# A change to a kernel

A Trainium2 kernel in raw Bass. Each change is traced through the code before it is run; then its result is given, and at the end why.

## The inputs

From the reference program:

~~~python
kernel_name = 'mk_gnn_resnorm_d2_gnn_r8_f32ec6'
~~~

The reference program's inputs, by name, type and shape:

~~~text
x: float32 [6250, 256]
src: int32 [106250]
dst: int32 [106250]
edge_weight1: float32 [106250, 1]
L0_gnn_mW1: float32 [513, 256]
L0_gnn_mb1: float32 [256]
L0_gnn_ln_g: float32 [256]
L0_gnn_ln_b: float32 [256]
L0_gnn_mW2: float32 [256, 256]
L0_gnn_mb2: float32 [256]
L0_gnn_uW1: float32 [512, 256]
L0_gnn_ub1: float32 [256]
L0_gnn_uW2: float32 [256, 256]
L0_gnn_ub2: float32 [256]
L1_gnn_W: float32 [256, 256]
L1_gnn_b: float32 [256]
~~~

## The kernel

This version passes the check below. Parts that the changes do not touch are left out, as marked.

~~~python
import concourse.bass as bass
from concourse import mybir
from contextlib import ExitStack
N = 6250
D = 256
E = 106250
P = 128
H = D // P
LN_EPS = 1e-5
QT = 4
TILES = -(-E // P)
CHUNKS = -(-TILES // P)
FULL = E // P
REST = E - FULL * P
NB = 125
BLOCKS = N // NB
QUADS = -(-(TILES + BLOCKS - 1) // QT)
VISITS = QUADS * QT
ROWS = N + NB
PAD = N
SUMROWS = 50 * P
TABLES = QT
PARTS = 3
# ... lines 24 to 30 stand in the diff
RING = 64
RING_QUADS = RING // QT
WIDE = 8
# ... lines 34 to 38 left out
def gnn(nc, x, src, dst, edge_w, mW1, mb1, ln_g, ln_b, mW2, mb2, uW1, ub1, uW2, ub2, W, b, out):
# ... lines 40 to 43 left out
    p_tab = nc.dram_tensor("p_tab", (ROWS, D), f32, kind="Internal").ap()
    rec_tab = nc.dram_tensor("rec_tab", (CHUNKS * P * P, 3), f32, kind="Internal").ap()
    x1_tab = nc.dram_tensor("x1_tab", (ROWS, D), f32, kind="Internal").ap()
    loc_tab = nc.dram_tensor("loc_tab", (1, VISITS * P), bf16, kind="Internal").ap()
    wgt_tab = nc.dram_tensor("wgt_tab", (PARTS, VISITS * P), bf16, kind="Internal").ap()
    sums = [nc.dram_tensor(f"sum_{r}", (SUMROWS, D), f32, kind="Internal").ap() for r in range(TABLES)]
    with ExitStack() as ctx:
        def sb(name, shape, dt=f32):
            return ctx.enter_context(nc.sbuf_tensor(name, shape, dt))
        def sem(name):
            return ctx.enter_context(nc.semaphore(name))
        ident = sb("ident", [P, P])
# ... lines 56 to 63 left out
        BIG_W = BLOCKS * PARTS * D // 2
        RING0_W = RING * D
        WORK_W = 10240
        arena = sb("arena", [P, BIG_W + RING0_W + WORK_W])
        big = arena[:, 0:BIG_W].bitcast(bf16).rearrange("p (j k d) -> p j k d", j=BLOCKS, k=PARTS)
# ... lines 69 to 74 left out
        vloc = sb("vloc", [P, VISITS])
        vtab = sb("vtab", [P, VISITS], i32)
        vblk, vslot, tslot, wslot = (vtab[32 * i:32 * i + 1, :] for i in range(4))
        esrc = sb("esrc", [P, CHUNKS * P], i32)
        ekey = sb("ekey", [P, CHUNKS * P])
# ... lines 80 to 90 left out
        def cut(shape, dt=f32, parts=P):
            n = 1
            for m in shape:
                n *= m
            words = n if dt != bf16 else n // 2
            ap = arena[:, at_[0]:at_[0] + words]
            at_[0] += words
            assert at_[0] <= at_[1], at_
            ap = ap if dt == f32 else ap.bitcast(dt)
            names = "abcd"[:len(shape)]
            ap = ap.rearrange(f"p ({' '.join(names)}) -> p {' '.join(names)}", **dict(zip(names, shape)))
            return ap[0:parts]
# ... lines 103 to 112 left out
        ends = cut([2, CHUNKS, P])
# ... lines 114 to 117 left out
        vdst = cut([VISITS])
        wrest = cut([2, VISITS])
        viota = cut([VISITS])
        viota_i = cut([VISITS]).bitcast(i32)
        VCH = -(-VISITS // P)
        locv = cut([VCH, P], bf16)
        wleft = cut([VCH, P])
# ... lines 125 to 133 stand in the diff
        b2f = cut([3, D])
# ... lines 135 to 140 stand in the diff
        agg = cut([2, D])
        col = cut([2, 2 * H, P])
        xin = cut([2, D])
# ... lines 144 to 153 left out
        wl = cut([H, D])
        region(BIG_W + RING0_W + WORK_W - 2048, 2048)
        same1 = cut([2, QT, NB])
        cut([24])
# ... lines 158 to 164 stand in the diff
        dif = sb("dif", [P, 2, QT, 2])
        sidx = sb("sidx", [P, 2, QT], i32)
        bst = sb("bst", [P, 2, QT, 6])
        mom = sb("mom", [P, 2, 5, QT])
        nwt = sb("nwt", [P, 2, 4, QT])
        tnum_i = sb("tnum_i", [P, CHUNKS], i32)
# ... lines 171 to 187 left out
        ps = ctx.enter_context(nc.psum_tensor("ps", [P, 8, 512], f32))
        PM, PZ, PP, PK = 0, 2, 4, 6
        def flat(ap):
            return ap.rearrange("p a b -> p (a b)")
        SPLIT = ((0, 112), (112, NB))
        GROUP = 10
        STORES = 32 * (BLOCKS // GROUP)
        def by_place(rows_, group):
            return rows_[group * GROUP * NB:(group + 1) * GROUP * NB, :].rearrange("(j p) d -> p j d", p=NB)
        s_const, s_constc, s_zeroed, s_pad = sem("s_const"), sem("s_constc"), sem("s_zeroed"), sem("s_pad")
        s_edges, s_weights, s_tables = sem("s_edges"), sem("s_weights"), sem("s_tables")
        s_ends, s_tile, s_prev, s_range = sem("s_ends"), sem("s_tile"), sem("s_prev"), sem("s_range")
# ... lines 200 to 207 stand in the diff
        s_down, s_flag, f_ends, f_tile, f_prev, f_range = (sem("s_down"), sem("s_flag"), sem("f_ends"), sem("f_tile"),
                                                           sem("f_prev"), sem("f_range"))
        f_seq, f_count, f_based, f_ready, f_copied, f_done, f_load, f_back = (
            sem("f_seq"), sem("f_count"), sem("f_based"), sem("f_ready"), sem("f_copied"), sem("f_done"), sem("f_load"),
            sem("f_back"))
        s_xrows, s_x1st, s_out, s_ones, s_padrows = (sem("s_xrows"), sem("s_x1st"), sem("s_out"), sem("s_ones"),
                                                     sem("s_padrows"))
        s_slots, s_esrct, s_esrc = sem("s_slots"), sem("s_esrct"), sem("s_esrc")
        s_vtr, s_wvis, s_vtab, s_late = sem("s_vtr"), sem("s_wvis"), sem("s_vtab"), sem("s_late")
        s_ring = [sem(f"s_ring{i}") for i in range(WIDE)]
# ... lines 218 to 220 left out
        e = [{n: sem(f"e{l}_{n}") for n in EDGE[l]} for l in range(2)]
        BLOCK = ["load0", "load1", "xcopy", "half", "agg", "cnt", "cols", "colev", "hmm", "hpre", "hid", "hcols", "hcolev",
                 "omm", "oadd", "res", "stat", "mom", "newt", "norm"]
        k = [{n: sem(f"b{l}_{n}") for n in BLOCK} for l in range(2)]
        s_mean, s_biased, s_shift = sem("s_mean"), sem("s_biased"), sem("s_shift")
        s_norm1 = {n: sem(f"s_norm1_{n}") for n in ("dve", "act")}
        block = ctx.enter_context(nc.Block())
        def steps(eng, n, lag, step, ahead=0, by=2, slots=2, first=4):
            lo = max(first, (lag + 3) // by * by)
            hi = (n - ahead) // by * by
            for q in range(-ahead, lo):
                step(q, q % slots)
            with eng.Fori(lo // by, hi // by) as it:
                for k_ in range(by):
                    step(it * by + k_, k_ % slots)
            for q in range(hi, n + lag):
                step(q, q % slots)
        TAIL_QUADS = QUADS - TILE_QUADS
        TAIL = TAIL_QUADS + 1
        SHARE = BLOCKS - GROUP // 2
        def whole_blocks(j):
# ... lines 242 to 248 stand in the diff
                step(q, q % 4)
            with eng.Fori(1, hi // 4) as it:
                for k_ in range(4):
# ... lines 252 to 254 left out
        def live(q, n):
            return not isinstance(q, int) or 0 <= q < n
        def half_count(q):
            return q // 2 + 1
        def later(q, n):
            return not isinstance(q, int) or q >= n
        def inverse_root(dve, v, w, sem_, at, beside=lambda i: None):
            nc.vector.tensor_scalar(w[2].bitcast(i32), v.bitcast(i32), 1, None, ALU.logical_shift_right)\
                .then_inc(sem_, 1)
            nc.vector.tensor_scalar(w[1], v, -0.5, None, ALU.mult).then_inc(sem_, 1)
# ... lines 265 to 269 left out
            for i in range(NEWTON):
                dve.wait_ge(sem_, at + 3 + 3 * i)
                nc.vector.tensor_tensor(w[2], w[3], w[3], ALU.mult).then_inc(sem_, 1)
                beside(2 + 3 * i)
                dve.wait_ge(sem_, at + 4 + 3 * i)
                nc.vector.tensor_tensor(w[0], w[2], w[1], ALU.mult).then_inc(sem_, 1)
                beside(3 + 3 * i)
                dve.wait_ge(sem_, at + 5 + 3 * i)
# ... lines 278 to 286 stand in the diff
        def tiles_down(eng):
            eng.wait_ge(s_flag, 1)
            return eng.value_load(down_i[0:1, 0:1], min_val=0, max_val=TILES)
        @block.sync
        def _(sp):
# ... lines 292 to 301 left out
            for dest, arr in ((w1, mW1[0:2 * D, :]), (w2, mW2)):
                sp.dma_start(dest[:, :, :], arr.rearrange("(k p) d -> p k d", p=P)).then_inc(s_weights, 16)
            for dest, row in ((w1cf[:, 0, :], mW1[2 * D:2 * D + 1, :]), (b1b[:, :], mb1), (b2f[:, 0, :], mb2)):
                row = row if len(row.shape) == 2 else row.rearrange("(a n) -> a n", a=1)
                sp.dma_start(dest, row.to_broadcast([P, D])).then_inc(s_weights, 16)
            for a, row in enumerate((ln_g, ln_b)):
# ... lines 308 to 345 stand in the diff
                sp.dma_start(lrow[0:NB, par, :], loc_tab[:, bass.ds(v * (QT * P), QT * P)].to_broadcast([NB, QT * P]))\
                    .then_inc(e[0][f"loc{par}"], 16)
                sp.dma_start(hott[NB:P, par, :, :].rearrange("p u n -> p (u n)"),
                             wgt_tab[:, bass.ds(v * (QT * P), QT * P)]).then_inc(e[0][f"wgt{par}"], 16)
            def store_places():
                sp.wait_ge(s_wvis, 5)
                whole = VISITS // P
                for held, row in ((locv, loc_tab[0, :]), *((wvis[:, i], wgt_tab[i, :]) for i in range(PARTS))):
                    row = row.rearrange("(v n) -> v n", n=P)
# ... lines 355 to 365 stand in the diff
            message_loop(sp, step_0)
            sp.wait_ge(e[0]["qexp"], 2 * QUADS)
            for g in range(BLOCKS // GROUP):
                for a, z in SPLIT:
# ... lines 370 to 373 left out
            for dest, row in ((ub1b, ub1), (ub2b, ub2), (blb, b)):
                sp.dma_start(dest[:, :], row.rearrange("(a n) -> a n", a=1).to_broadcast([P, D])).then_inc(s_late, 16)
            for u in range(QT):
                sp.wait_ge(e[0][f"added{u}"], 16 * TILE_QUADS)
            def load_0(q, par):
                if later(q, 2):
                    sp.wait_ge(k[0]["half"], q - 1)
                for r in range(TABLES):
                    sp.dma_start(blk[:, par, r, :], sums[r][bass.ds(q * NB, P), :]).then_inc(k[0][f"load{par}"], 16)
# ... lines 383 to 390 left out
            def load_1(q, par):
                if later(q, 2):
                    sp.wait_ge(k[1]["res"], q - 1)
                sp.dma_start(xin[:, par, :], x1_tab[bass.ds(q * NB, P), :]).then_inc(k[1][f"load{par}"], 16)
# ... lines 395 to 407 left out
        def _(pool):
            nc.gpsimd.memset(loaded[:, 0:2, CHUNKS - 1, :].bitcast(i32), PAD).then_inc(s_pad, 2)
            nc.gpsimd.memset(loaded[:, 2, CHUNKS - 1, :], 0.0).then_inc(s_pad, 1)
            nc.gpsimd.memset(zeros[:, :], 0.0).then_inc(s_zeroed, 1)
            nc.gpsimd.memset(ident[:, :], 0.0).then_inc(s_constc, 1)
# ... lines 413 to 417 left out
            nc.gpsimd.iota(trash_i[:, :], pattern=[[0, QT]], base=N, channel_multiplier=1).then_inc(s_constc, 1)
            nc.gpsimd.iota(tnum_i[:, :], pattern=[[P, CHUNKS]], base=0, channel_multiplier=1).then_inc(s_constc, 1)
# ... lines 420 to 430 left out
            nc.gpsimd.tensor_copy(identh[:, :], ident[:, :]).then_inc(s_const, 1)
            nc.gpsimd.tensor_copy(nodes[:, :], viota_i[:, 0:NB]).then_inc(s_const, 1)
            pool.wait_ge(s_const, 10)
# ... lines 434 to 439 stand in the diff
                    nc.gpsimd.tensor_copy(f_slot_i[:, :], f_pos_i[:, bass.ds(c, 1)]).then_inc(f_copied, 1)
                    nc.gpsimd.tensor_copy(f_slot[:, :], f_rec[:, bass.ds(c, 1), :].rearrange("p a d -> p (a d)"))\
                        .then_inc(f_copied, 1)
                    pool.wait_ge(f_copied, 2 * (c + 1))
                    pool.sem_inc(s_turn_pool, 1)
                    pool.indirect_dma_start(
                        out=rec_tab[:, :], out_offset=bass.IndirectOffsetOnAxis(ap=f_slot_i[:, 0:1], axis=0),
                        in_=f_slot[:, :], in_offset=None).then_inc(f_done, 16)
                place(0)
                with pool.Fori(1, W_ALL) as c:
                    pool.wait_ge(f_done, 16 * c)
                    pool.sem_inc(s_turn_pool, 1)
# ... lines 452 to 463 stand in the diff
                if g >= RING_QUADS:
                    pool.wait_ge(e[0]["silu"], 2 * (g - RING_QUADS + 1))
                for u in range(QT):
                    tile = g * QT + u
                    pool.indirect_dma_start(
                        out=ring0[:, tile % RING, :], out_offset=None, in_=p_tab[:, :],
                        in_offset=bass.IndirectOffsetOnAxis(ap=esrc[:, tile:tile + 1], axis=0))\
                        .then_inc(e[0][f"gat{g % 4}"], 16)
            def add(q, par):
                pool.wait_ge(e[0]["tot"], q + 1)
                pool.wait_ge(e[0]["sidx"], q + 1)
                for u in range(QT):
                    if q >= 1:
                        pool.wait_ge(e[0][f"added{u}"], q * 16)
                    pool.indirect_dma_start(
                        out=sums[u][:, :], in_=tot[:, par, u, :], in_offset=None,
                        out_offset=bass.IndirectOffsetOnAxis(ap=sidx[:, par, u:u + 1], axis=0),
                        compute_op=ALU.add).then_inc(e[0][f"added{u}"], 16)
            for q in range(-LAG - 1, TILE_QUADS + 2):
# ... lines 483 to 489 stand in the diff
            def copy_x(q, par):
                if later(q, 2):
                    pool.wait_ge(k[0]["cols"], q - 1)
                    pool.sem_inc(s_turn_pool, 1)
                nc.gpsimd.tensor_copy(xin[0:NB, par, :], rows[0:NB, bass.ds(q, 1), 0:D]
# ... lines 495 to 501 stand in the diff
                    pool.wait_ge(e[1]["agg"], tile - (LATER_RING - BEHIND) + 1)
                pool.indirect_dma_start(
                    out=ring[:, tile % LATER_RING, 0:D], out_offset=None, in_=x1_tab[:, :],
                    in_offset=bass.IndirectOffsetOnAxis(ap=esrc[:, tile:tile + 1], axis=0))\
                    .then_inc(s_ring[tile // QT % WIDE], 16)
            def add_bias(q, par):
                pool.wait_ge(s_mean, q + 1)
                if later(q, 2):
                    pool.wait_ge(k[1]["res"], q - 1)
                    pool.sem_inc(s_turn_pool, 1)
# ... lines 512 to 515 left out
        def _(pe):
# ... lines 517 to 524 left out
            pe.wait_ge(s_down, 2)
            nc.tensor.matmul(ps[:, PP, 0:1], onesf[:, :], down[:, CHUNKS:CHUNKS + 1], start=True, stop=True)\
                .then_inc(s_down, 1)
# ... lines 528 to 536 left out
            HV = VISITS // 2
            def sum_picks(bank, stationary, which, c, first, final):
                for v in range(2):
                    last = nc.tensor.matmul(ps[:, bank + v, 0:HV], stationary,
# ... lines 541 to 547 stand in the diff
                    pe.wait_ge(s_epart, 3)
                for i in range(2):
                    sum_picks(2, dparts[:, i, c, :], 0, c, i == 0, i == 1)
                if c == 0:
                    pe.wait_ge(s_epart, 6)
# ... lines 553 to 592 stand in the diff
                if later(q, 1):
                    pe.wait_ge(s["same"], q)
                for u in range(QT):
                    for i in range(2):
                        last = nc.tensor.matmul(ps[:, PK, u * P:(u + 1) * P],
# ... lines 598 to 617 left out
            def expand(q, par, blocks_):
                pe.wait_ge(s["hott"], q + 1)
                pe.wait_ge(s[f"wgt{par}"], half_count(q) * 16)
# ... lines 621 to 639 left out
            def step_0(q, k_):
# ... lines 641 to 650 left out
                if live(q, TILE_QUADS):
                    keys(q, par)
# ... lines 653 to 661 stand in the diff
            for kd in range(H):
                for kh in range(H):
                    last = nc.tensor.transpose(ps[:, PK, (kd * H + kh) * P:(kd * H + kh + 1) * P],
                                               wl[:, kh, kd * P:(kd + 1) * P], ident[:, :])
# ... lines 666 to 668 left out
            def columns(q, par):
# ... lines 670 to 673 left out
                for c in range(2 * H):
                    part = (xin[0:NB, par, c * P:(c + 1) * P] if c < H
# ... lines 676 to 730 left out
            pe.wait_ge(s_slots, 9)
# ... lines 732 to 767 left out
                    for u in range(QT):
                        beside(u)
# ... lines 770 to 796 stand in the diff
                ac.load([slot_reg], tslot[:, bass.ds(q, 1)])
                return ring0[:, bass.ds(ac.snap(slot_reg, min_val=0, max_val=RING - QT), QT), :]
            def silu(q, par, v, rows_):
                if v == 0:
                    ac.wait_ge(s["pre"], QT * (q + LAG) if not isinstance(q, int) else QT * min(q + LAG, QUADS))
                    if later(q, 2):
                        ac.wait_ge(s["ztr"], 2 * (q - 1))
                    ac.sem_inc(s_turn_act, 1)
# ... lines 805 to 830 left out
            def total(q, par):
                ac.wait_ge(s["ded"], q + 1)
                if later(q, 2):
                    for u in range(QT):
                        ac.wait_ge(s[f"added{u}"], (q - 1) * 16)
                    ac.sem_inc(s_turn_act, 1)
# ... lines 837 to 839 left out
            def step_0(q, k_):
                par = k_ % 2
                if live(q, TILE_QUADS):
                    rows_ = slots(q)
# ... lines 844 to 911 left out
        def _(dve):
# ... lines 913 to 942 left out
            with dve.If(tiles_down(dve) > 0):
# ... lines 944 to 958 left out
                def block_places(q):
# ... lines 960 to 969 left out
                    dve.sem_inc(f_count, 1)
# ... lines 971 to 981 left out
                dve.sem_inc(f_ready, 1)
# ... lines 983 to 988 left out
            def split(first, rest, parts, sem_):
                left = [first, *rest]
                yield nc.vector.tensor_copy(parts[0], first).then_inc(sem_, 1)
                for i in range(PARTS - 1):
                    dve.wait_ge(sem_, 2 * i + 1)
                    yield nc.vector.tensor_tensor(left[i + 1], left[i], parts[i], ALU.subtract).then_inc(sem_, 1)
                    dve.wait_ge(sem_, 2 * i + 2)
                    yield nc.vector.tensor_copy(parts[i + 1], left[i + 1]).then_inc(sem_, 1)
            def weight_rows():
                dve.wait_ge(s_weights, 16 * 9)
                yield from split(w1cf[:, 0, :], [w1cf[:, 1, :], w1cf[:, 0, :]], [w1cp[:, i, :] for i in range(PARTS)],
                                 s_wpart)
                yield from split(b2f[:, 0, :], [b2f[:, 1, :], b2f[:, 2, :]], [b2p[:, i, :] for i in range(PARTS)],
                                 s_bias)
                dve.wait_ge(s_bias, 5)
                yield nc.vector.tensor_scalar(b2f[:, 0, :], b2p[:, 0, :], ident[:, 0:1], None, ALU.mult)\
                    .then_inc(s_range, 1)
                dve.wait_ge(s_range, 3)
                yield nc.vector.scalar_tensor_tensor(out=b2f[:, 1, :], in0=b2p[:, 1, :], scalar=ident[:, 1:2],
                                                     in1=b2f[:, 0, :], op0=ALU.mult, op1=ALU.add).then_inc(s_range, 1)
                dve.wait_ge(s_range, 4)
                yield nc.vector.scalar_tensor_tensor(out=b2r[:, :], in0=b2p[:, 2, :], scalar=ident[:, 2:3],
                                                     in1=b2f[:, 1, :], op0=ALU.mult, op1=ALU.add).then_inc(s_bias, 1)
            weights_ = weight_rows()
            HV = VISITS // 2
            def edge_parts():
# ... lines 1015 to 1018 left out
                nc.vector.tensor_tensor(dparts[:, 1], dval, dparts[:, 0], ALU.subtract).then_inc(s_epart, 1)
                nc.vector.tensor_tensor(wleft[:, :, :], wval, wparts[:, 0], ALU.subtract).then_inc(s_epart, 1)
                dve.wait_ge(s_epart, 4)
# ... lines 1022 to 1028 stand in the diff
                    .then_inc(s_pick, 1)
                dve.wait_ge(s_pick, 2 * c + 1)
                nc.vector.scalar_tensor_tensor(out=pickh[:, c % 2, 0, :], in0=viota[:, :], scalar=first_v[:, c:c + 1],
                                               in1=pickh[:, c % 2, 1, :], op0=ALU.is_ge, op1=ALU.subtract)\
# ... lines 1033 to 1055 stand in the diff
                dve.wait_ge(s_visit, 2)
                yield nc.vector.tensor_scalar(pick[:, 0, :], vloc[:, :], 0.0, None, ALU.is_ge).then_inc(s_visit, 1)
                dve.wait_ge(s_visit, 3)
                yield nc.vector.scalar_tensor_tensor(out=pick[:, 1, :], in0=vloc[:, :], scalar=float(NB),
                                                     in1=pick[:, 0, :], op0=ALU.is_lt, op1=ALU.mult)\
                    .then_inc(s_visit, 1)
                dve.wait_ge(s_visit, 4)
# ... lines 1063 to 1070 stand in the diff
                yield nc.vector.tensor_copy(ekeyh[:, 0, :], ekey[:, :]).then_inc(s_esrc, 1)
                dve.wait_ge(s_esrc, 3)
                yield nc.vector.tensor_tensor(ekeyh[:, 1, :], ekey[:, :], ekeyh[:, 0, :], ALU.subtract)\
                    .then_inc(s_esrc, 1)
# ... lines 1075 to 1083 stand in the diff
                yield nc.vector.tensor_tensor(wvis[:, 2], wleft[:, :, :], wvis[:, 1], ALU.subtract).then_inc(s_wvis, 1)
                dve.wait_ge(s_blk, 2)
                yield nc.vector.tensor_tensor(viota[:, :], viota[:, :], vdst[:, :], ALU.subtract).then_inc(s_slots, 1)
                dve.wait_ge(s_slots, 1)
                yield nc.vector.tensor_scalar(wrest[:, 0, :], viota[:, :], 1.0 / RING, (RING - 1) / (2.0 * RING),
                                              ALU.mult, ALU.subtract).then_inc(s_slots, 1)
                dve.wait_ge(s_slots, 2)
                yield nc.vector.tensor_scalar(wrest[:, 0, :], wrest[:, 0, :], ROUND, None, ALU.add).then_inc(s_slots, 1)
                dve.wait_ge(s_slots, 3)
                yield nc.vector.tensor_scalar(wrest[:, 0, :], wrest[:, 0, :], ROUND, None, ALU.subtract)\
                    .then_inc(s_slots, 1)
                dve.wait_ge(s_slots, 4)
                yield nc.vector.scalar_tensor_tensor(out=vslot[:, :], in0=wrest[32:33, 0, :], scalar=float(-RING),
                                                     in1=viota[32:33, :], op0=ALU.mult, op1=ALU.add)\
                    .then_inc(s_slots, 1)
                dve.wait_ge(s_slots, 5)
                yield nc.vector.tensor_scalar(wrest[:, 0, :], viota[:, :], 1.0 / LATER_RING,
                                              (LATER_RING - 1) / (2.0 * LATER_RING), ALU.mult, ALU.subtract)\
                    .then_inc(s_slots, 1)
                dve.wait_ge(s_slots, 6)
                yield nc.vector.tensor_scalar(wrest[:, 0, :], wrest[:, 0, :], ROUND, None, ALU.add).then_inc(s_slots, 1)
                dve.wait_ge(s_slots, 7)
                yield nc.vector.tensor_scalar(wrest[:, 0, :], wrest[:, 0, :], ROUND, None, ALU.subtract)\
                    .then_inc(s_slots, 1)
                dve.wait_ge(s_slots, 8)
                yield nc.vector.scalar_tensor_tensor(out=wslot[:, :], in0=wrest[96:97, 0, :], scalar=float(-LATER_RING),
# ... lines 1110 to 1137 stand in the diff
                if later(q, 2):
                    dve.wait_ge(s["keyt"], q - 1)
                    dve.wait_ge(s["sidx"], q - 1)
                    dve.sem_inc(s_turn_dve, 1)
                nc.vector.tensor_copy(key[:, par, :], ekey[:, bass.ds(q * QT, QT)])
                nc.vector.tensor_copy(keyh[:, par, :, :], ekeyh[:, :, bass.ds(q * QT, QT)]).then_inc(s["keys"], 1)
            def one_hot(v, par):
                dve.wait_ge(s[f"loc{par}"], half_count(v) * 16)
                if later(v, 2):
                    dve.wait_ge(s["qexp"], 2 * (v - 1))
                    dve.sem_inc(s_turn_dve, 1)
# ... lines 1149 to 1164 left out
            def norm(q, par, beside):
# ... lines 1166 to 1173 left out
                nc.vector.tensor_tensor(m[:, 0], bst[:, par, :, 1], bst[:, par, :, 4], ALU.subtract).then_inc(s["mom"], 1)
# ... lines 1175 to 1177 left out
                nc.vector.scalar_tensor_tensor(out=m[:, 0], in0=m[:, 0], scalar=0.25, in1=m[:, 0],
                                               op0=ALU.mult, op1=ALU.mult).then_inc(s["mom"], 1)
                dve.wait_ge(s["mom"], 7 * q + 3)
                nc.vector.tensor_scalar(m[:, 2], m[:, 2], 1.0 / D, LN_EPS, ALU.mult, ALU.add).then_inc(s["mom"], 1)
                nc.vector.tensor_scalar(m[:, 4], m[:, 1], 0.5, None, ALU.mult).then_inc(s["mom"], 1)
# ... lines 1183 to 1190 left out
                for u in range(QT):
                    last = nc.vector.tensor_scalar(act[:, par, u, :], act[:, par, u, :], m[:, 4, u:u + 1],
                                                   nwt[:, par, 3, u:u + 1], ALU.subtract, ALU.mult)
                last.then_inc(s["norm"], 1)
# ... lines 1195 to 1201 stand in the diff
                        dve.wait_ge(s["dup"], QT * q)
                nc.vector.tensor_tensor_reduce(out=scr[:, u, :], in0=same[:, par, u, :], in1=lower[:, :],
                                               scale=1.0, scalar=0.0, op0=ALU.mult, op1=ALU.add,
                                               accum_out=dup[:, par, u:u + 1]).then_inc(s["dup"], 1)
            def sum_rows(q, par, part):
# ... lines 1207 to 1215 left out
                else:
                    if later(q, 2):
                        for u in range(QT):
                            dve.wait_ge(s[f"added{u}"], (q - 1) * 16)
                        dve.sem_inc(s_turn_dve, 1)
# ... lines 1221 to 1415 left out
~~~

## The check

Each version is built for the chip and then run in the instruction-level simulator with its race detector on. The run must end, and the outputs must be finite and agree with the reference within bounds. A version can fail by a data race, a semaphore race, a deadlock, NaN or inf, wrong values, a read of memory that it has not written, or a refusal by the build. The simulator fills memory that was never written with NaN and refuses most reads of bytes that still belong to an earlier tile.

## Change 1, to the kernel above

~~~diff
--- before.py
+++ after.py
@@ -24,7 +24,8 @@
 CW = D + 1
 ROUND = 1.5 * 2.0 ** 23
 MAGIC = 0x5F3759DF
-XSLOTS = 4
+XGROUP = 5
+PAIR = 2
 NEWTON = 3
 NEWTON_OPS = 3 + 3 * NEWTON
 TILE_QUADS = -(-TILES // QT)
@@ -125,9 +126,8 @@
         wvis = cut([PARTS, VCH, P], bf16)
         w1 = cut([2 * H, D])
         b1b = cut([D])
-        pcol = cut([2, H, P])
-        pxin = cut([XSLOTS, D], parts=NB)
-        prow = cut([2, D], parts=NB)
+        pxin = cut([2, XGROUP, D], parts=NB)
+        prow = cut([2, PAIR, D], parts=NB)
         qres = cut([2, D], parts=NB)
         w1cf = cut([2, D])
         w1cp = cut([PARTS, D], bf16)
@@ -135,6 +135,12 @@
         b2p = cut([PARTS, D], bf16)
         nextp = cut([P])
         wrap = cut([P])
+        XT0 = BIG_W - BLOCKS * H * P
+        xt = arena[:, XT0:BIG_W].rearrange("p (j h n) -> p j h n", j=BLOCKS, h=H)
+        W_PARTS = ((0, 16, 0), (16, 33, 25), (33, BLOCKS, BLOCKS))
+        for a_, z_, done_ in W_PARTS:
+            assert z_ * (PARTS * D // 2) <= XT0 + done_ * H * P
+        assert (BLOCKS - 1) * (PARTS * D // 2) <= XT0 + (BLOCKS - 1) * H * P
         region(BIG_W + RING0_W, WORK_W)
         blk = cut([2, TABLES, D])
         half = cut([2, 2, D])
@@ -158,7 +164,8 @@
         blb = cut([D])
         wt = cut([H, D])
         scr = sb("scr", [P, QT, P])
-        zeros = scr[:, 0:D // P, :].rearrange("p a n -> p (a n)")
+        zeros = scr[:, :, :].rearrange("p a n -> p (a n)")
+        ZW = QT * P
         key = sb("key", [P, 2, QT])
         keyh = sb("keyh", [P, 2, 2, QT], bf16)
         dup = sb("dup", [P, 2, QT])
@@ -200,8 +207,9 @@
         s_epart, s_blk, s_pick, s_picked, s_visit = (sem("s_epart"), sem("s_blk"), sem("s_pick"), sem("s_picked"),
                                                      sem("s_visit"))
         s_bias, s_wpart, s_wrow, s_wtr, s_wt = sem("s_bias"), sem("s_wpart"), sem("s_wrow"), sem("s_wtr"), sem("s_wt")
-        s_xload = [sem(f"s_xload{i}") for i in range(XSLOTS)]
-        s_xt, s_xtev, s_pqmm, s_prow, s_q1, s_qr, s_q2, s_q3 = (
+        s_xload = [sem(f"s_xload{i}") for i in range(2)]
+        s_qmm = sem("s_qmm")
+        s_xt, s_xtev, s_pmm, s_prow, s_q1, s_qr, s_q2, s_q3 = (
             sem("s_xt"), sem("s_xtev"), sem("s_pqmm"), sem("s_prow"), sem("s_q1"), sem("s_qr"), sem("s_q2"), sem("s_q3"))
         s_pst = [sem("s_pst0"), sem("s_pst1")]
         s_turn_pool, s_turn_dve, s_turn_act = sem("s_turn_pool"), sem("s_turn_dve"), sem("s_turn_act")
@@ -242,7 +250,7 @@
             return range(max(0, QT * j - 2), min(BLOCKS, QT * j + 2))
         assert QT * TILE_QUADS >= TILES + 1 and QT * TAIL_QUADS + 2 >= BLOCKS
         AHEAD = LAG + 2
-        PLACES_AT, WTR_AT = 28, 8
+        PICKS_AT, ESRC_AT, WTR_AT, PLACES_AT = 3, 12, 15, 40
         def message_loop(eng, step):
             hi = (TILE_QUADS - LAG) // 4 * 4
             for q in range(-AHEAD, 4):
@@ -278,9 +286,14 @@
                 nc.vector.scalar_tensor_tensor(out=w[3], in0=w[0], scalar=1.5, in1=w[3], op0=ALU.add, op1=ALU.mult)\
                     .then_inc(sem_, 1)
                 beside(4 + 3 * i)
+        ZPIECES = 5
         def zero_sums(eng, table):
-            eng.dma_start(table.rearrange("(p a) d -> p a d", p=P),
-                          zeros[:, :].unsqueeze(1).to_broadcast([P, SUMROWS // P, D])).then_inc(s_tables, 16)
+            rows_ = SUMROWS // P * D // ZW
+            whole = table.rearrange("(p a b) d -> p a (b d)", p=P, a=rows_)
+            for i in range(ZPIECES):
+                n = rows_ // ZPIECES
+                eng.dma_start(whole[:, i * n:(i + 1) * n, :], zeros[:, :].unsqueeze(1).to_broadcast([P, n, ZW]))\
+                    .then_inc(s_tables, 16)
         def visit_blocks(eng, q, regs):
             eng.load(regs, vblk[:, bass.ds(q * QT, QT)])
             return [eng.snap(reg, min_val=0, max_val=BLOCKS - 1) for reg in regs]
@@ -308,38 +321,21 @@
                 for h in range(H):
                     sp.dma_start(gb[:, h, a:a + 1], row[h * P:(h + 1) * P].rearrange("(p a) -> p a", a=1))\
                         .then_inc(s_weights, 16)
-            def zero_tables():
-                sp.wait_ge(s_zeroed, 1)
-                for t in (p_tab, x1_tab):
-                    sp.dma_start(t[N:ROWS, :], zeros[0:NB, :]).then_inc(s_padrows, 16)
-                for t in sums[0:1]:
-                    zero_sums(sp, t)
+            def load_x(g):
+                if g >= 2:
+                    sp.wait_ge(s_xt, XGROUP * (g - 1))
+                rows_ = x[g * XGROUP * NB:(g + 1) * XGROUP * NB, :].rearrange("(j p) d -> p j d", p=NB)
+                for a, z in SPLIT:
+                    sp.dma_start(pxin[a:z, g % 2, :, :], rows_[a:z]).then_inc(s_xload[g % 2], 16)
+            for g in range(2):
+                load_x(g)
+            sp.wait_ge(s_zeroed, 1)
+            for t in (p_tab, x1_tab):
+                sp.dma_start(t[N:ROWS, :], zeros[0:NB, 0:D]).then_inc(s_padrows, 16)
             with sp.If(tiles_down(sp) > 0):
                 sp.wait_ge(f_done, 16 * W_ALL)
                 sp.dma_start(f_sorted.rearrange("p (k e) -> p k e", k=CHUNKS),
                              rec_tab.rearrange("(k r e) a -> r k (e a)", r=P, e=P)).then_inc(f_load, 16)
-            def pq_step(q, k):
-                n = q + XSLOTS - 1
-                if live(n, BLOCKS):
-                    if later(n, XSLOTS):
-                        sp.wait_ge(s_xt, q)
-                    for a, z in SPLIT:
-                        sp.dma_start(pxin[a:z, (k - 1) % XSLOTS, :], x[bass.ds(n * NB + a, z - a), :])\
-                            .then_inc(s_xload[(k - 1) % XSLOTS], 16)
-                if live(q - 1, BLOCKS):
-                    o = (k - 1) % 2
-                    sp.wait_ge(s_prow, q)
-                    for a, z in SPLIT:
-                        sp.dma_start(p_tab[bass.ds((q - 1) * NB + a, z - a), :], prow[a:z, o, :])\
-                            .then_inc(s_pst[o], 16)
-                if isinstance(q, int) and q == -1:
-                    zero_tables()
-                if isinstance(q, int) and q == PLACES_AT:
-                    store_places()
-                if isinstance(q, int) and q == BLOCKS - 4:
-                    sp.wait_ge(s_vtab, 16 * 2 * (1 + PARTS))
-                    for v in range(2):
-                        place_rows(v, v)
             def place_rows(v, par):
                 if later(v, 2):
                     sp.wait_ge(e[0]["qexp"], 2 * (v - 1))
@@ -355,11 +351,29 @@
                     sp.dma_start(row[0:whole * P, :].rearrange("(c v) n -> v c n", v=P), held[:, 0:whole, :])\
                         .then_inc(s_vtab, 16)
                     sp.dma_start(row[whole * P:VISITS, :], held[0:VISITS - whole * P, whole, :]).then_inc(s_vtab, 16)
-                sp.wait_ge(s_wpart, 5)
-                sp.dma_start(big[NB:P, :, :, :].rearrange("p j k d -> p j (k d)"),
+            def weight_rows(part):
+                a, z, done = W_PARTS[part]
+                if done:
+                    sp.wait_ge(s_qmm, done)
+                sp.dma_start(big[NB:P, a:z, :, :].rearrange("p j k d -> p j (k d)"),
                              w1cp[0:PARTS, :, :].rearrange("p k d -> p (k d)").unsqueeze(1)
-                             .to_broadcast([PARTS, BLOCKS, PARTS * D])).then_inc(s_wrow, 16)
-            steps(sp, BLOCKS, 1, pq_step, ahead=XSLOTS - 1, by=XSLOTS, slots=XSLOTS, first=32)
+                             .to_broadcast([PARTS, z - a, PARTS * D])).then_inc(s_wrow, 16)
+            for i in range(BLOCKS // PAIR):
+                if PAIR * i % XGROUP < PAIR and 2 <= PAIR * i // XGROUP + 1 < BLOCKS // XGROUP:
+                    load_x(PAIR * i // XGROUP + 1)
+                if PAIR * i == PLACES_AT:
+                    store_places()
+                    sp.wait_ge(s_wpart, 5)
+                    weight_rows(0)
+                sp.wait_ge(s_prow, PAIR * (i + 1))
+                rows_ = p_tab[PAIR * i * NB:PAIR * (i + 1) * NB, :].rearrange("(j p) d -> p j d", p=NB)
+                for a, z in SPLIT:
+                    sp.dma_start(rows_[a:z], prow[a:z, i % 2, :, :]).then_inc(s_pst[i % 2], 16)
+            sp.wait_ge(s_vtab, 16 * 2 * (1 + PARTS))
+            for v in range(2):
+                place_rows(v, v)
+            for part in range(1, len(W_PARTS)):
+                weight_rows(part)
             def step_0(q, k_):
                 if live(q + LAG + 2, QUADS) and not (isinstance(q, int) and q + LAG < 0):
                     place_rows(q + LAG + 2, (k_ + LAG) % 2)
@@ -434,6 +448,9 @@
             nc.gpsimd.iota(tslot[:, 0:13 * RING_QUADS], pattern=[[0, 13], [QT, RING_QUADS]], base=0, channel_multiplier=0)\
                 .then_inc(s_constc, 1)
             pool.wait_ge(s_constc, 8)
+            pool.wait_ge(s_zeroed, 1)
+            for t in sums:
+                zero_sums(pool, t)
             with pool.If(tiles_down(pool) > 0):
                 pool.wait_ge(f_ready, 5)
                 def place(c):
@@ -452,12 +469,10 @@
                     place(c)
             pool.wait_ge(s_padrows, 16 * 2)
             for par in (0, 1):
-                pool.wait_ge(s_pst[par], 32 * BLOCKS // 2)
+                pool.wait_ge(s_pst[par], 32 * ((BLOCKS // PAIR + 1 - par) // 2))
             pool.wait_ge(s_vtab, 16 * 2 * (1 + PARTS))
             pool.wait_ge(s_esrc, 4)
-            pool.wait_ge(s_bias, 6)
-            pool.wait_ge(s_q3, BLOCKS)
-            pool.wait_ge(s_wrow, 16)
+            pool.wait_ge(s_slots, 9)
             def gather_0(g):
                 if g >= 4:
                     pool.wait_ge(e[0]["pre"], QT * (g - 3))
@@ -483,7 +498,7 @@
                 if q + LAG + 1 < TILE_QUADS:
                     gather_0(q + LAG + 1)
                 if q == 2:
-                    pool.wait_ge(s_tables, 16 * TABLES)
+                    pool.wait_ge(s_tables, 16 * TABLES * ZPIECES)
                 if q >= 2:
                     add(q - 2, q % 2)
             pool.wait_ge(s_xrows, STORES)
@@ -495,7 +510,7 @@
                                       .rearrange("p a d -> p (a d)")).then_inc(k[0]["xcopy"], 1)
             steps(pool, BLOCKS, 0, copy_x)
             pool.wait_ge(s_x1st, STORES)
-            pool.wait_ge(s_tables, 16 * TABLES)
+            pool.wait_ge(s_tables, 16 * TABLES * ZPIECES)
             pool.wait_ge(s_esrc, 1)
             for tile in range(TILE_QUADS * QT):
                 if tile >= LATER_RING - BEHIND:
@@ -541,7 +556,7 @@
                                             pickh[:, c % 2, which, v * HV:(v + 1) * HV],
                                             start=c == 0 and first, stop=c == CHUNKS - 1 and final)
                 return last
-            for c in range(CHUNKS):
+            def chunk(c):
                 pe.wait_ge(s_pick, 2 * (c + 1))
                 sum_picks(0, ones[:, :], 1, c, True, True)
                 if c == 0:
@@ -553,40 +568,59 @@
                 for i in range(PARTS):
                     last = sum_picks(4, wparts[:, i, c, :], 0, c, i == 0, i == PARTS - 1)
                 last.then_inc(s_picked, 1)
-            for c in range(CHUNKS):
-                last = nc.tensor.transpose(ps[:, PK + c // 4, c % 4 * P:(c % 4 + 1) * P], ends[:, 0, c, :], ident[:, :])
-            last.then_inc(s_esrct, 1)
             def by_visit(rows_, bank):
                 for c in range(VCH):
                     m = min(P, VISITS - c * P)
                     last = nc.tensor.transpose(ps[0:m, bank + c // 4, c % 4 * P:(c % 4 + 1) * P],
                                                rows_[:, c * P:c * P + m], ident[:, :])
                 last.then_inc(s_vtr, 1)
-            pe.wait_ge(s_visit, 2)
-            by_visit(vloc[:, :], PP)
-            def pq_step(q, k):
-                if isinstance(q, int) and q == WTR_AT:
-                    pe.wait_ge(s_visit, 5)
-                    pe.wait_ge(s_esrc, 2)
-                    by_visit(wrest[:, 1, :], PK)
+            def p_step(q):
+                par = q % 2
                 if live(q, BLOCKS):
-                    pe.wait_ge(s_xload[k], (q // XSLOTS + 1) * 32)
+                    g = q // XGROUP
+                    if q % XGROUP == 0:
+                        pe.wait_ge(s_xload[g % 2], (g // 2 + 1) * 32)
                     if later(q, 2):
                         pe.wait_ge(s_xtev, q - 1)
                     for h in range(H):
-                        last = nc.tensor.transpose(ps[:, PZ + k % 2, h * P:h * P + NB],
-                                                   pxin[:, k, h * P:(h + 1) * P], ident[0:NB, 0:NB])
+                        last = nc.tensor.transpose(ps[:, PK, par * D + h * P:par * D + h * P + NB],
+                                                   pxin[:, g % 2, q % XGROUP, h * P:(h + 1) * P], ident[0:NB, 0:NB])
                     last.then_inc(s_xt, 1)
                 if live(q - 1, BLOCKS):
-                    o = (k - 1) % 2
+                    o = 1 - par
                     pe.wait_ge(s_xtev, q)
                     if later(q - 1, 2):
-                        pe.wait_ge(s_qr, q - 2)
+                        pe.wait_ge(s_prow, q - 2)
                     for h in range(H):
-                        last = nc.tensor.matmul(ps[0:NB, PM + o, :], pcol[:, o, h, 0:NB], w1[:, h:2 * H:H, :],
+                        last = nc.tensor.matmul(ps[0:NB, PK + 1, o * D:(o + 1) * D], xt[:, q - 1, h, 0:NB], w1[:, h, :],
                                                 start=h == 0, stop=h == H - 1)
-                    last.then_inc(s_pqmm, 1)
-            steps(pe, BLOCKS, 1, pq_step, by=XSLOTS, slots=XSLOTS, first=12)
+                    last.then_inc(s_pmm, 1)
+                if PICKS_AT <= q < PICKS_AT + CHUNKS:
+                    chunk(q - PICKS_AT)
+                if q == ESRC_AT:
+                    pe.wait_ge(s_blk, 1)
+                    for c in range(CHUNKS):
+                        last = nc.tensor.transpose(ps[:, PM + c // 4, c % 4 * P:(c % 4 + 1) * P], ends[:, 0, c, :],
+                                                   ident[:, :])
+                    last.then_inc(s_esrct, 1)
+                    pe.wait_ge(s_visit, 2)
+                    by_visit(vloc[:, :], PP)
+                if q == WTR_AT:
+                    pe.wait_ge(s_visit, 5)
+                    by_visit(wrest[:, 1, :], PZ)
+            pe.wait_ge(s_down, 2)
+            for q in range(BLOCKS + 1):
+                p_step(q)
+            pe.wait_ge(s_esrc, 2)
+            def q_step(q, par):
+                if later(q, 2):
+                    pe.wait_ge(s_qr, q - 1)
+                for h in range(H):
+                    last = nc.tensor.matmul(ps[0:NB, PM + par, 0:D], xt[:, q, h, 0:NB], w1[:, H + h, :],
+                                            start=h == 0, stop=h == H - 1)
+                last.then_inc(s_qmm, 1)
+            for q in range(BLOCKS):
+                q_step(q, q % 2)
             s = e[0]
             def keys(q, par):
                 pe.wait_ge(s["keys"], q + 1)
@@ -653,9 +687,8 @@
                 if live(q - 1, TILE_QUADS):
                     main(q - 1, 1 - par)
             pe.wait_ge(s_bias, 6)
-            pe.wait_ge(s_wrow, 16)
+            pe.wait_ge(s_wrow, 16 * len(W_PARTS))
             pe.wait_ge(s_q3, BLOCKS)
-            pe.wait_ge(s_esrc, 2)
             message_loop(pe, step_0)
             pe.wait_ge(s_late, 16 * 6)
             pe.wait_ge(s["same"], TILE_QUADS)
@@ -770,27 +803,20 @@
             block_1(BLOCKS, BLOCKS % 2)
         @block.scalar
         def _(ac):
-            def pq_step(q, par):
+            for q in range(BLOCKS):
+                ac.wait_ge(s_xt, q + 1)
+                nc.scalar.activation(xt[:, q, :, 0:NB],
+                                     ps[:, PK, q % 2 * D:(q % 2 + 1) * D].rearrange("p (h n) -> p h n", h=H)[:, :, 0:NB],
+                                     ACT.Copy).then_inc(s_xtev, 1)
+            def q_step(q, par):
                 if live(q, BLOCKS):
-                    ac.wait_ge(s_xt, q + 1)
-                    if later(q, 2):
-                        ac.wait_ge(s_pqmm, q - 1)
-                    nc.scalar.activation(pcol[:, par, :, 0:NB],
-                                         ps[:, PZ + par, 0:H * P].rearrange("p (h n) -> p h n", h=H)[:, :, 0:NB],
-                                         ACT.Copy).then_inc(s_xtev, 1)
+                    ac.wait_ge(s_qmm, q + 1)
+                    nc.scalar.activation(big[0:NB, q, 0, :], ps[0:NB, PM + par, 0:D], ACT.Copy).then_inc(s_q1, 1)
                 if live(q - 1, BLOCKS):
-                    ac.wait_ge(s_prow, q)
-                    ac.sem_inc(s_turn_act, 1)
-                    nc.scalar.activation(big[0:NB, bass.ds(q - 1, 1), 0, :].rearrange("p a d -> p (a d)"),
-                                         ps[0:NB, PM + 1 - par, D:2 * D], ACT.Copy).then_inc(s_q1, 1)
-                if live(q - 2, BLOCKS):
-                    ac.wait_ge(s_qr, q - 1)
-                    ac.sem_inc(s_turn_act, 1)
-                    nc.scalar.activation(big[0:NB, bass.ds(q - 2, 1), 1, :].rearrange("p a d -> p (a d)"),
-                                         qres[:, par, :], ACT.Copy).then_inc(s_q2, 1)
-            steps(ac, BLOCKS, 2, pq_step, by=4)
-            for t in sums[1:TABLES]:
-                zero_sums(ac, t)
+                    ac.wait_ge(s_qr, q)
+                    nc.scalar.activation(big[0:NB, q - 1, 1, :], qres[:, 1 - par, :], ACT.Copy).then_inc(s_q2, 1)
+            for q in range(BLOCKS + 1):
+                q_step(q, q % 2)
             s = e[0]
             slot_reg = ac.alloc_register("act_slot")
             def slots(q):
@@ -1022,7 +1048,7 @@
                 nc.vector.tensor_copy(wparts[:, 1], wleft[:, :, :]).then_inc(s_epart, 1)
                 dve.wait_ge(s_epart, 5)
                 nc.vector.tensor_tensor(wparts[:, 2], wleft[:, :, :], wparts[:, 1], ALU.subtract).then_inc(s_epart, 1)
-            for c in range(CHUNKS):
+            def pick_chunk(c):
                 if c >= 2:
                     dve.wait_ge(s_picked, c - 1)
                 nc.vector.tensor_scalar(pickh[:, c % 2, 1, :], viota[:, :], next_v[:, c:c + 1], None, ALU.is_ge)\
@@ -1033,23 +1059,18 @@
                     .then_inc(s_pick, 1)
                 if c == 0:
                     edge_parts()
-                else:
-                    next(weights_, None)
-                    next(weights_, None)
-            dve.wait_ge(s_picked, CHUNKS)
-            nc.vector.tensor_tensor(vdst[:, :].rearrange("p (a v) -> p a v", a=2),
-                                    viota[:, :].rearrange("p (a v) -> p a v", a=2), ps[:, 0:2, 0:HV], ALU.subtract)\
-                .then_inc(s_blk, 1)
             def picked(a):
                 return ps[:, 2 * a:2 * a + 2, 0:HV]
             def halves(ap):
                 return ap.rearrange("p (a v) -> p a v", a=2)
-            dve.wait_ge(s_blk, 1)
-            nc.vector.scalar_tensor_tensor(out=halves(vloc[:, :]), in0=halves(vdst[:, :]), scalar=float(-NB),
-                                           in1=picked(1), op0=ALU.mult, op1=ALU.add).then_inc(s_visit, 1)
-            nc.vector.tensor_copy(halves(wrest[:, 0, :]), picked(2)).then_inc(s_visit, 1)
-            for _ in weights_:
-                pass
+            def take_picks():
+                dve.wait_ge(s_picked, CHUNKS)
+                nc.vector.tensor_tensor(halves(vdst[:, :]), halves(viota[:, :]), picked(0), ALU.subtract)\
+                    .then_inc(s_blk, 1)
+                dve.wait_ge(s_blk, 1)
+                nc.vector.scalar_tensor_tensor(out=halves(vloc[:, :]), in0=halves(vdst[:, :]), scalar=float(-NB),
+                                               in1=picked(1), op0=ALU.mult, op1=ALU.add).then_inc(s_visit, 1)
+                nc.vector.tensor_copy(halves(wrest[:, 0, :]), picked(2)).then_inc(s_visit, 1)
             def by_visit(bank):
                 return flat(ps[:, bank:bank + 2, :])[:, 0:VCH * P].rearrange("p (c n) -> p c n", c=VCH)
             def visit_tables():
@@ -1063,8 +1084,8 @@
                 yield nc.vector.tensor_tensor(wrest[:, 1, :], wrest[:, 0, :], pick[:, 1, :], ALU.mult)\
                     .then_inc(s_visit, 1)
                 dve.wait_ge(s_esrct, 1)
-                yield nc.vector.tensor_copy(esrc[:, :], flat(ps[:, PK:PK + 2, :])[:, 0:CHUNKS * P]).then_inc(s_esrc, 1)
-                yield nc.vector.tensor_copy(ekey[:, :], flat(ps[:, PK:PK + 2, :])[:, 0:CHUNKS * P]).then_inc(s_esrc, 1)
+                yield nc.vector.tensor_copy(esrc[:, :], flat(ps[:, PM:PM + 2, :])[:, 0:CHUNKS * P]).then_inc(s_esrc, 1)
+                yield nc.vector.tensor_copy(ekey[:, :], flat(ps[:, PM:PM + 2, :])[:, 0:CHUNKS * P]).then_inc(s_esrc, 1)
                 dve.wait_ge(s_vtr, 1)
                 yield nc.vector.tensor_copy(locv[:, :, :], by_visit(PP)).then_inc(s_wvis, 1)
                 dve.wait_ge(s_esrc, 2)
@@ -1075,9 +1096,9 @@
                 dve.wait_ge(s_blk, 1)
                 yield nc.vector.tensor_copy(vblk[:, :], vdst[0:1, :]).then_inc(s_blk, 1)
                 dve.wait_ge(s_vtr, 2)
-                yield nc.vector.tensor_copy(wvis[:, 0], by_visit(PK)).then_inc(s_wvis, 1)
+                yield nc.vector.tensor_copy(wvis[:, 0], by_visit(PZ)).then_inc(s_wvis, 1)
                 dve.wait_ge(s_wvis, 2)
-                yield nc.vector.tensor_tensor(wleft[:, :, :], by_visit(PK), wvis[:, 0], ALU.subtract).then_inc(s_wvis, 1)
+                yield nc.vector.tensor_tensor(wleft[:, :, :], by_visit(PZ), wvis[:, 0], ALU.subtract).then_inc(s_wvis, 1)
                 dve.wait_ge(s_wvis, 3)
                 yield nc.vector.tensor_copy(wvis[:, 1], wleft[:, :, :]).then_inc(s_wvis, 1)
                 dve.wait_ge(s_wvis, 4)
@@ -1110,28 +1131,41 @@
                                                      in1=viota[96:97, :], op0=ALU.mult, op1=ALU.add)\
                     .then_inc(s_slots, 1)
             visits_ = visit_tables()
-            def pq_step(q, par):
+            TAKE_AT = PICKS_AT + CHUNKS
+            def p_step(q):
+                dve.wait_ge(s_pmm, q + 1)
+                pair, slot = q // PAIR, q // PAIR % 2
+                if pair >= 2:
+                    dve.wait_ge(s_pst[slot], pair // 2 * 32)
+                nc.vector.tensor_tensor(prow[:, slot, q % PAIR, :], ps[0:NB, PK + 1, q % 2 * D:(q % 2 + 1) * D],
+                                        b1b[0:NB, :], ALU.add).then_inc(s_prow, 1)
+                if q < CHUNKS:
+                    pick_chunk(q)
+                elif q < TAKE_AT:
+                    next(weights_, None)
+                    next(weights_, None)
+                elif q == TAKE_AT:
+                    take_picks()
+                else:
+                    for _ in range(2):
+                        if next(visits_, None) is None:
+                            next(weights_, None)
+            for q in range(BLOCKS):
+                p_step(q)
+            assert next(visits_, None) is None and next(weights_, None) is None
+            def q_step(q, par):
                 if live(q, BLOCKS):
-                    dve.wait_ge(s_pqmm, q + 1)
+                    dve.wait_ge(s_q1, q + 1)
                     if later(q, 2):
-                        dve.wait_ge(s_pst[par], half_count(q - 2) * 32)
                         dve.wait_ge(s_q3, q - 1)
-                    nc.vector.tensor_tensor(prow[:, par, :], ps[0:NB, PM + par, 0:D], b1b[0:NB, :], ALU.add)\
-                        .then_inc(s_prow, 1)
-                    dve.wait_ge(s_q1, q + 1)
-                    nc.vector.tensor_tensor(qres[:, par, :], ps[0:NB, PM + par, D:2 * D],
-                                            big[0:NB, bass.ds(q, 1), 0, :].rearrange("p a d -> p (a d)"),
-                                            ALU.subtract).then_inc(s_qr, 1)
+                    nc.vector.tensor_tensor(qres[:, par, :], ps[0:NB, PM + par, 0:D], big[0:NB, q, 0, :], ALU.subtract)\
+                        .then_inc(s_qr, 1)
                 if live(q - 1, BLOCKS):
-                    o = 1 - par
                     dve.wait_ge(s_q2, q)
-                    nc.vector.tensor_tensor(big[0:NB, bass.ds(q - 1, 1), 2, :].rearrange("p a d -> p (a d)"),
-                                            qres[:, o, :], big[0:NB, bass.ds(q - 1, 1), 1, :]
-                                            .rearrange("p a d -> p (a d)"), ALU.subtract).then_inc(s_q3, 1)
-                if isinstance(q, int):
-                    next(visits_, None)
-            steps(dve, BLOCKS, 1, pq_step, by=4, first=20)
-            assert next(visits_, None) is None
+                    nc.vector.tensor_tensor(big[0:NB, q - 1, 2, :], qres[:, 1 - par, :], big[0:NB, q - 1, 1, :],
+                                            ALU.subtract).then_inc(s_q3, 1)
+            for q in range(BLOCKS + 1):
+                q_step(q, q % 2)
             dve.wait_ge(s_slots, 9)
             s = e[0]
             def stage_keys(q, par):
@@ -1195,7 +1229,7 @@
             def count_before(q, par, u):
                 if u == 0:
                     if isinstance(q, int) and q == 0:
-                        dve.wait_ge(s_tables, 16 * TABLES)
+                        dve.wait_ge(s_tables, 16 * TABLES * ZPIECES)
                         dve.wait_ge(s_padrows, 16 * 2)
                     dve.wait_ge(s["same"], q + 1)
                     if later(q, 1):
~~~

### Trace

1. Hunks in order.
- Constants: `XSLOTS` goes; `XGROUP = 5`, `PAIR = 2` come.
- Arena cuts: `pcol` goes, `pxin` is [2,5,256], `prow` is [2,2,256], and `xt` overlays the upper part of `big`.
- `zeros` covers all of `scr`, with `ZW = 512`.
- Semaphores: two `s_xload`, new `s_qmm`, and `s_pmm` replaces `s_pqmm`.
- `PICKS_AT, ESRC_AT, WTR_AT, PLACES_AT = 3, 12, 15, 40`.
- `zero_sums` runs in 5 pieces, moved to the gpsimd queue.
- sync: grouped x loads, paired `p_tab` stores, `weight_rows` in three parts.
- gpsimd: changed waits before `gather_0`, and `s_tables` thresholds times 5.
- PE: `chunk`, `p_step` on banks 6 and 7, then `q_step` on banks 0 and 1. The `esrc` transposes move to PM, the second `by_visit` to PZ.
- scalar: `xt` evacuation, then `q_step`.
- vector: `pick_chunk`, `take_picks`, `p_step`, `q_step`; reads follow the moved banks.

2. Does `xt` collide with `big`? BIG_W = 50·3·256/2 = 19200 words, so XT0 = 19200 − 12800 = 6400. Block q of `big` ends at 384(q+1), and `xt[q+1]` starts at 6400+256(q+1). The first stays at or below the second while q+1 ≤ 50. q=0 gives 384 against 6656, q=25 gives 9984 against 13056, and q=49 ends at 19200 with all of `xt` consumed. The scalar engine writes block q after `ac.wait_ge(s_qmm, q + 1)`. For weight rows, part 0 ends at 6144 < 6400. Part 1 ends at 12672 ≤ 12800 after `s_qmm` 25, and part 2 waits for 50. The overlay is sound.

3. The zero DMAs: rows_ = 50·256/512 = 25, five pieces of 5, covering 25 rows of 512 words per partition. Four tables give 16·4·5 = 320, which is what all three waits name. `scr` is next written behind the vector wait for 320. The memset covers the widened `zeros[:, :]`, and the pool waits on `s_zeroed`.

4. x loads: groups 0 and 1 load up front. The condition holds at i=3, 5, 8, 10, 13, 15, 18, 20, loading g=2..9; i=0 and i=23 are excluded. `load_x(2)` waits `s_xt` 5, which frees group 0. PE at q=10 waits `s_xload[0]` for 64, so each load has the right count.

5. Stores: 25 pairs, 13 on slot 0 and 12 on slot 1. The pool waits 32·13 and 32·12. Vector pair 2 waits 32, pair 24 waits 12·32 on slot 0. These agree.

6. Can the new interleaving deadlock? `chunk(0)` on PE is at q=3 and needs `s_pick` 2 and `s_epart`, made by vector p_step(0), which needs only `s_pmm` 1 from PE q=1. `take_picks` at vector q=10 needs `s_picked` 7, from PE q=9. PE q=12 needs `s_blk` 1 and `s_visit` 2, both from vector q=10. PE q=15 needs `s_visit` 5; the visit generator starts at q=11 and reaches it near q=12 as far as printed. The 78 `next` calls from q=11 to 49 outnumber the printed visit yields plus the seven weight yields left. sync at i=20 needs `s_wvis` 5 and `s_wpart` 5, met long before. No cycle appears.

7. Reused banks: the `esrc` transposes overwrite banks 0 and 1 after `pe.wait_ge(s_blk, 1)`, when `picked(0)` is read. `by_visit` on PP follows `s_visit` 2, and on PZ follows `s_visit` 5, past the read of `picked(1)`. `q_step` on PM follows `pe.wait_ge(s_esrc, 2)`. All are ordered.

8. Banks in `p_step`. Both halves of the transpose buffer are in bank PK = 6: `ps[:, PK, par * D + h * P:...]`. Trip q=1: PE writes columns 256..508 and increments `s_xt` to 2. The scalar engine then reads those columns. Trip q=2: PE waits `pe.wait_ge(s_xtev, q - 1)`, that is 1, so only evacuation 0 is finished, and writes columns 0..252 of bank 6. What orders this write after scalar evacuation 1? The matmul before it, for block 0, waits only `s_xtev` 1. Evacuation 1 would make `s_xtev` 2, and nothing demands 2 before the transposes of q=2. So PE writes and the scalar engine reads bank 6 in the same quadrants, unordered, at different columns.

9. Do disjoint columns help? The Trainium skill's PSUM page says that collisions go by bank and 32-partition quadrant, and that a different address in the same bank and quadrant still collides. It gives a hardware error and mostly wrong reads. The before version put these in `PZ + k % 2`, separate banks. A middle trip, q=30: PE waits `s_xtev` 29, while evacuation 29 (the thirtieth) may be running. The same overlap recurs up to q=49.

10. Bank 7: PE writes `ps[0:NB, PK + 1, o * D:...]` for block q−1 after `pe.wait_ge(s_prow, q - 2)`. At q=3 that is `s_prow` 1, so vector block 0 is read; block 1, in the other half of bank 7, may still be under read. The transposes of q=3 wait for scalar work only. This is a second unordered PE-write and vector-read pair in one bank. In `q_step` the halves sit in PM+0 and PM+1, and scalar then vector read a bank in turn through `s_q1`, so that phase is clean.

11. Removed ordering for weights. Vector `p_step(0)` reads `b1b` while `dve.wait_ge(s_weights, 16 * 9)` now first runs at q=7. The old vector code drained `weights_` before adding. Old PE also reached `w1` behind `s_visit` 2, which came after that wait. New PE starts with `pe.wait_ge(s_down, 2)`, already met. A wait on `s_weights` may stand in left-out PE or vector lines, so this remains only a further suspicion.

12. Gathers before Q is done: `gather_0(0..3)` needs `s_slots` 9 and writes 16 slots, 4096 words of `ring0`; g=4 needs `pre`, which follows PE's `s_q3` wait. Whether any live setup buffer lies in those words depends on left-out region lines, as does the space total (printed growth is 1792 words).

13. Weighing: overlay, counts and wait graph hold. The unordered same-bank accesses in banks 6 and 7 arise from the second trip on and sit entirely in printed lines; the possible missing `s_weights` order would be the same kind of fault. The forecast is a data race, met as a PSUM bank conflict in `p_step`.

Verdict before the run: it fails with a data race (chance of passing: 20 in 100).

### Result

The version failed with a data race.

~~~text
PsumBankConflict: PSUM bank conflict (core 0): Activation READ(ps) and the earlier PE WRITE(ps) both use PSUM bank 6, partitions 0-31, and nothing orders them: the earlier instruction is PE instruction #7 and engine Activation is only synchronized with PE instructions through #5.
Prior Instruction I-10752 :  PE Matmult out=[dt.float32@ps_set+3456:[[4096, 128], [1, 125]]] in=[dt.float32@ident_set:[[128, 125], [1, 125]], dt.float32@arena_set+38192:[[45824, 125], [1, 128]]] start_tensor_calc=True stop_tensor_calc=True is_transpose=True tile_size=(128, 128) tile_position=(0, 0)  update:S[s_xt]++1
Current Instruction I-18197 : ACT Activation wait:S[s_xt]>=1 out=[dt.float32@arena_set+6400:[[45824, 128], [128, 2], [1, 125]]] in=[dt.float32@ps_set+3072:[[4096, 128], [128, 2], [1, 125]], 0, 1, 0] func=ActivationFunctionType.Copy  update:S[s_xtev]++1
~~~

## Trying a fix

Step 8 found it: ACT reads `ps_set+3072`, bank 6, block 0; PE #7 wrote `ps_set+3456`, block 1's second transpose; ACT is ordered only through #5. Step 10 gives bank 7's twin. Single-buffer waits must order both; step 11's weight wait is likely missing too.

~~~diff
--- before.py
+++ after.py
@@ -581,6 +581,6 @@
                     if q % XGROUP == 0:
                         pe.wait_ge(s_xload[g % 2], (g // 2 + 1) * 32)
-                    if later(q, 2):
-                        pe.wait_ge(s_xtev, q - 1)
+                    if later(q, 1):
+                        pe.wait_ge(s_xtev, q)
                     for h in range(H):
                         last = nc.tensor.transpose(ps[:, PK, par * D + h * P:par * D + h * P + NB],
@@ -590,6 +590,6 @@
                     o = 1 - par
                     pe.wait_ge(s_xtev, q)
-                    if later(q - 1, 2):
-                        pe.wait_ge(s_prow, q - 2)
+                    if later(q - 1, 1):
+                        pe.wait_ge(s_prow, q - 1)
                     for h in range(H):
                         last = nc.tensor.matmul(ps[0:NB, PK + 1, o * D:(o + 1) * D], xt[:, q - 1, h, 0:NB], w1[:, h, :],
@@ -610,4 +610,5 @@
                     by_visit(wrest[:, 1, :], PZ)
             pe.wait_ge(s_down, 2)
+            pe.wait_ge(s_weights, 16 * 9)
             for q in range(BLOCKS + 1):
                 p_step(q)
@@ -1151,4 +1152,5 @@
                         if next(visits_, None) is None:
                             next(weights_, None)
+            dve.wait_ge(s_weights, 16 * 9)
             for q in range(BLOCKS):
                 p_step(q)
~~~

Transposes of block q now follow evacuation q-1, and the matmul of block q-1 follows the vector read of block q-2, so banks 6 and 7 each have one user at a time. Vector work at q only needs PE trips up to q+2, which the new waits still allow. The weight waits use the existing total of 144. The main remaining risk is a hidden overlap of `xt` or an early gather with a buffer cut in left-out lines. Chance of passing: 62 in 100.

The patched version passed the check.

The run confirms that the two guards order banks 6 and 7 in the simulator; the patched version was not run on a chip. It cures the fault, giving up the overlap of block q's transposes with evacuation q-1, and likewise for products. Both `s_weights` waits guess at left-out lines; no run tested them alone. Once their setup reads are done, banks 0 to 3 could hold two buffers again.

## Why change 1 failed

The rule comes from the skill's PSUM page: accesses of two engines must be ordered by bank and 32-partition quadrant, and disjoint columns do not help. Before the change `PZ + k % 2` and `PM + o` gave each buffer its own bank, so a wait lagging by one buffer was enough.

A chip would be exposed too: the page reports PSUM_COLLISION, status 1004 and mostly wrong reads when such accesses overlap. This kernel was not run on one.

The trace in hindsight. The forecast was right, by the right cause. Steps 8 and 9 decided it. Step 8 opened with block 2's write against evacuation 1; the message names an earlier pair, block 1's write against evacuation 0, where no wait runs at all.

Step 12 has one false figure: "printed growth is 1792 words". The old cuts sum to 512 + 1024 + 512 = 2048, the new to 2560 + 1024 = 3584, so growth is 1536.

Step 10's second fault, in bank 7, is real by the code, and the patched version mends it with the full `s_prow` wait. Step 11's doubt stays open, since the patch adds the waits it asks for. Step 12's doubt rested on left-out lines; the patch leaves those gathers alone, and the patched version passed the simulator.

To carry over. When a PSUM double buffer is squeezed from two banks into two column ranges of one bank, check each PE write, the first unguarded trips included, against the other engine's read of the other half. A wait that lags by one buffer no longer orders them.
